# Expert loop: per-block up-projection weights fetched by VectorE into a two-slot SBUF buffer, TensorE then reading them at fixed addresses

A Trainium2 kernel in raw Bass, reviewed for correctness before it was run.

## The reference

~~~python
import numpy as np
import jax
import jax.numpy as jnp
def _softmax(x, axis=-1):
    return jax.nn.softmax(x, axis=axis)
def _gelu(x):
    return jax.nn.gelu(x, approximate=True)
def _silu(x):
    return jax.nn.silu(x)
def _sigmoid(x):
    return jax.nn.sigmoid(x)
def _layernorm(x, axis=-1, eps=1e-05):
    m = jnp.mean(x, axis=axis, keepdims=True)
    v = jnp.var(x, axis=axis, keepdims=True)
    return (x - m) / jnp.sqrt(v + eps)
def _scatter_add(tgt, idx, src, axis=0):
    return tgt.at[idx].add(src)
def _segment_sum(src, seg, n):
    return jax.ops.segment_sum(src, seg, n)
kernel_name = 'mk_flamingo_gated_d1_seqx_r8_6d6b5d'
def setup_inputs(seed: int=0):
    np.random.seed(seed)
    _w = jnp.asarray
    def _rec_inputs():
        import jax
        import jax.numpy as jnp
        _rk = jax.random.key(seed)
        x = 7.22e-05 + 1 * jax.random.normal(jax.random.fold_in(_rk, 1), (4, 256, 256), jnp.float32)
        _lenS = 256 - jax.random.randint(jax.random.fold_in(_rk, 7), (4,), 0, max(1, 256 // 4) + 1, jnp.int32)
        _lenS2 = 256 - jax.random.randint(jax.random.fold_in(_rk, 8), (4,), 0, max(1, 256 // 4) + 1, jnp.int32)
        _ctx_1024P = jax.random.normal(jax.random.fold_in(_rk, 11), (4, 16, 128), jnp.float32)
        _ctx_1024c = jax.random.dirichlet(jax.random.fold_in(_rk, 511), 0.3 * jnp.ones((16,), jnp.float32), (4, 256))
        _ctx_1024t = jnp.einsum('bsk,bkd->bsd', _ctx_1024c, _ctx_1024P)
        _ctx_1024t = _ctx_1024t * jax.lax.rsqrt(jnp.mean(jnp.square(_ctx_1024t)) + 1e-12) * 0.953939
        ctx_1024 = 2.81802e-05 + 1.00001 * (_ctx_1024t + 0.3 * jax.random.normal(jax.random.fold_in(_rk, 611), (4, 256, 128), jnp.float32))
        _g = jax.random.normal(jax.random.fold_in(_rk, 9001), (2, 1), jnp.float32)
        _g = jnp.sign(_g) * jnp.maximum(jnp.abs(_g), 1.0) + (_g == 0) * 1.0
        g_xattn = _g[0]
        g_ffn = _g[1]
        return (x, ctx_1024, g_xattn, g_ffn)
    x, ctx_1024, g_xattn, g_ffn = _rec_inputs()
    def _L0_xattn_setup():
        import jax, jax.numpy as jnp
        import numpy as np
        key = jax.random.key(seed)
        ks = jax.random.split(key, 6)
        B, L, N, C, D = (8, 64, 256, 128, 128)
        return {'teacher_logits': jax.random.normal(ks[0], (B, L, N), dtype=jnp.float32), 'teacher_features': jax.random.normal(ks[1], (B, N, C), dtype=jnp.float32), 'Wq': jax.random.normal(ks[2], (D, C), dtype=jnp.float32) * (1.0 / np.sqrt(C)), 'bq': jnp.zeros((D,), dtype=jnp.float32), 'Wk': jax.random.normal(ks[3], (D, C), dtype=jnp.float32) * (1.0 / np.sqrt(C)), 'bk': jnp.zeros((D,), dtype=jnp.float32)}
    _L0_xattn_all = _L0_xattn_setup()
    _L0_xattn_in = {k: v for k, v in _L0_xattn_all.items() if k in ('Wq', 'bq', 'Wk', 'bk')}
    del _L0_xattn_all
    def _L0_ffn_setup():
        import jax, jax.numpy as jnp
        import numpy as np
        TOP_K = 2
        def _gelu(v):
            return jax.nn.gelu(v, approximate=False)
        key = jax.random.key(seed)
        ks = jax.random.split(key, 7)
        B, T, D, I, E = (2, 256, 256, 1024, 8)
        s = 0.02
        return {'x': jax.random.normal(ks[0], (B, T, D), jnp.float32), 'rw1': jax.random.normal(ks[1], (D, D // 2), jnp.float32) * s, 'rw2': jax.random.normal(ks[2], (D // 2, E), jnp.float32) * s, 'w1': jax.random.normal(ks[3], (E, D, I), jnp.float32) * s, 'b1': jax.random.normal(ks[4], (E, I), jnp.float32) * s, 'w2': jax.random.normal(ks[5], (E, I, D), jnp.float32) * s, 'b2': jax.random.normal(ks[6], (E, D), jnp.float32) * s}
    _L0_ffn_all = _L0_ffn_setup()
    _L0_ffn_in = {k: v for k, v in _L0_ffn_all.items() if k in ('rw1', 'rw2', 'w1', 'b1', 'w2', 'b2')}
    del _L0_ffn_all
    return {'x': x, 'ctx_1024': ctx_1024, 'g_xattn': g_xattn, 'g_ffn': g_ffn, 'L0_xattn_Wq': _L0_xattn_in['Wq'], 'L0_xattn_bq': _L0_xattn_in['bq'], 'L0_xattn_Wk': _L0_xattn_in['Wk'], 'L0_xattn_bk': _L0_xattn_in['bk'], 'L0_ffn_rw1': _L0_ffn_in['rw1'], 'L0_ffn_rw2': _L0_ffn_in['rw2'], 'L0_ffn_w1': _L0_ffn_in['w1'], 'L0_ffn_b1': _L0_ffn_in['b1'], 'L0_ffn_w2': _L0_ffn_in['w2'], 'L0_ffn_b2': _L0_ffn_in['b2']}
def reference(x, ctx_1024, g_xattn, g_ffn, L0_xattn_Wq, L0_xattn_bq, L0_xattn_Wk, L0_xattn_bk, L0_ffn_rw1, L0_ffn_rw2, L0_ffn_w1, L0_ffn_b1, L0_ffn_w2, L0_ffn_b2):
    import jax
    import jax.numpy as jnp
    def _L0_xattn_ref(teacher_logits, teacher_features, Wq, bq, Wk, bk):
        import jax, jax.numpy as jnp
        import numpy as np
        query = jnp.einsum('bnc,dc->bnd', teacher_features, Wq) + bq
        key = jnp.einsum('bnc,dc->bnd', teacher_features, Wk) + bk
        energy = jnp.einsum('bnd,bmd->bnm', query, key)
        attention = jax.nn.softmax(energy, axis=-1)
        x_m = jnp.einsum('bln,bmn->blm', teacher_logits, attention)
        return x_m
    def _L0_ffn_ref(x, rw1, rw2, w1, b1, w2, b2):
        import jax, jax.numpy as jnp
        import numpy as np
        TOP_K = 2
        def _gelu(v):
            return jax.nn.gelu(v, approximate=False)
        logits = _gelu(x @ rw1) @ rw2
        probs = jax.nn.softmax(logits, axis=-1)
        wgt, idx = jax.lax.top_k(probs, TOP_K)
        E = w1.shape[0]
        out = jnp.zeros_like(x)
        for e in range(E):
            Ye = _gelu(x @ w1[e] + b1[e]) @ w2[e] + b2[e]
            Ce = _gelu(b1[e]) @ w2[e] + b2[e]
            for k in range(TOP_K):
                mask = idx[..., k] == e
                active = jnp.any(mask).astype(x.dtype)
                term = jnp.where(mask[..., None], Ye, Ce)
                out = out + active * wgt[..., k:k + 1] * term
        return out
    x = x + jnp.tanh(g_xattn[0]) * _L0_xattn_ref(_layernorm(x, axis=-1), ctx_1024, L0_xattn_Wq, L0_xattn_bq, L0_xattn_Wk, L0_xattn_bk)
    x = x + jnp.tanh(g_ffn[0]) * _L0_ffn_ref(_layernorm(x, axis=-1), L0_ffn_rw1, L0_ffn_rw2, L0_ffn_w1, L0_ffn_b1, L0_ffn_w2, L0_ffn_b2)
    return x
_drawn_inputs = setup_inputs
def setup_inputs(seed=0):
    import zlib
    import numpy as np
    out = dict(_drawn_inputs(seed))
    spreads = {'L0_xattn_bq': (0.0, 0.1), 'L0_xattn_bk': (0.0, 0.8)}
    factors = {'L0_ffn_rw1': 4.026,
     'L0_ffn_rw2': 4.023,
     'L0_ffn_w1': 3.576,
     'L0_ffn_b1': 8.0,
     'L0_ffn_w2': 3.378,
     'L0_ffn_b2': 4.822}
    for name, (base, spread) in spreads.items():
        noise = np.random.default_rng([zlib.crc32(name.encode()), seed]).standard_normal(out[name].shape)
        drawn = base * np.exp(spread * noise) if base else spread * noise
        out[name] = jnp.asarray(drawn.astype(out[name].dtype))
    for name, factor in factors.items():
        out[name] = (out[name] * factor).astype(out[name].dtype)
    return out
~~~

## The kernel before

This version passed the check below.

Parts that the change does not touch are left out, as marked.

~~~python
import concourse.bass as bass
from concourse import mybir
from contextlib import ExitStack
P = 128
B, L, D = 4, 256, 256
C = 128
TOK = B * L
T = TOK // P
N_EXP, HID, TOPK = 8, 1024, 2
DC = D // P
HC = HID // P
RH = 128
EPS = 1e-5
BLOCKS = (TOPK * TOK + N_EXP + N_EXP * (P - 1)) // P
ROWS_X = 1 + TOK + N_EXP
ZERO_TOKEN = 1 + TOK
SECOND = 2 * TOK
ROWS_Y = SECOND + TOK + 1
SKIP = 8 * TOK
QPE = 4
QUARTERS = QPE * N_EXP
QW = D * HID // P // 2
RING = 6
BIG = 1e30
C_ID, C_UP, C_IOTA = 0, P, 2 * P
C_DESC = 3 * P
C_LT = C_DESC + N_EXP
C_THR = C_LT + N_EXP * N_EXP
C_BLK = C_THR + N_EXP
C_TOK = C_BLK + BLOCKS
C_DUM = C_TOK + T
C_ALL = C_DUM + 1
def flamingo_moe_kernel(nc, x, ctx_in, g_x, g_f, Wq, bq, Wk, bk, rw1, rw2, w1, b1, w2, b2, consts, out):
    F32, F16, BF16, I32 = mybir.dt.float32, mybir.dt.float16, mybir.dt.bfloat16, mybir.dt.int32
    ALU = mybir.AluOpType
    ACT = mybir.ActivationFunctionType
    X = mybir.AxisListType.X
    ctx = ExitStack()
    with ctx:
        def sb(name, shape, dt):
            return ctx.enter_context(nc.sbuf_tensor(name, shape, dt))
        def sem(name):
            return ctx.enter_context(nc.semaphore(name))
        x_table = nc.dram_tensor("x_table", [ROWS_X, 2 * D], F16, kind="Internal").ap()
        y_table = nc.dram_tensor("y_table", [ROWS_Y, D], F32, kind="Internal").ap()
        w_hi = sb("w_hi", [P, QUARTERS, QW], F16)
        w_lo = sb("w_lo", [P, QUARTERS, QW], BF16)
        w1_hi, w1_lo = [w[:, :, :].rearrange("p (e q) n -> p e q n", q=QPE) for w in (w_hi, w_lo)]
        w2_hi, w2_lo = [w[:, :, :].rearrange("p (e j q) (c n) -> p e j (q c) n", j=2, q=2, n=D) for w in (w_hi, w_lo)]
        stage = sb("stage", [P, RING, QW], F32)
        y_in = stage[:, :, :].rearrange("p a (b n) -> p (a b) n", n=D)
        cst = sb("cst", [P, C_ALL], F32)
        xs = sb("xs", [P, T, D], F32)
        lnx = sb("lnx", [P, T, D], F32)
        cf = sb("cf", [P, T, C], F32)
        cfT = sb("cfT", [P, TOK], F32)
        qT = sb("qT", [P, TOK], F32)
        kT = sb("kT", [P, TOK], F32)
        prob = sb("prob", [P, 2, 2, L], F32)
        probT = sb("probT", [P, 2, 2, L], F32)
        lnT = sb("lnT", [P, 2, 2, L], F32)
        split = [v[:, :].bitcast(F16).rearrange("p (u j n) -> p u j n", u=2, j=2)[:, u]
                 for v in (cfT, probT[:, :, :, :].rearrange("p a b n -> p (a b n)")) for u in range(2)]
        xnT = kT[:, :].rearrange("p (u c n) -> p u c n", u=2, c=2)
        rh = qT[:, 0:2 * L].rearrange("p (u n) -> p u n", u=2)
        early = prob[:, :, :, :].rearrange("p a b n -> p (a b n)")
        wqk = early[:, 0:2 * C].rearrange("p (a n) -> p a n", a=2)
        wqkT = early[:, 2 * C:4 * C].rearrange("p (a n) -> p a n", a=2)
        b1r = early[0:HC * N_EXP, 4 * C:4 * C + P]
        rw1_s = sb("rw1_s", [P, DC, RH], F32)
        rw2_s = sb("rw2_s", [P, N_EXP], F32)
        b1T = sb("b1T", [P, HC * N_EXP], F32)
        cb = sb("cb", [2 * N_EXP, D], F32)
        bqk = sb("bqk", [P, 2], F32)
        gate = sb("gate", [P, 2], F32)
        tg = sb("tg", [P, 2], F32)
        bns = sb("bns", [P, T, 6], F32)
        mv = sb("mv", [P, T, 2], F32)
# ... lines 79 to 81 left out
        rinv = sb("rinv", [P, T], F32)
        ident16 = sb("ident16", [P, P], F16)
        identb = sb("identb", [P, P], BF16)
        upper16 = sb("upper16", [P, P], F16)
        ones16 = sb("ones16", [P, P], F16)
        iota16 = sb("iota16", [P, P], F16)
        col0 = sb("col0", [P, P], F16)
        te = [P, T, N_EXP]
        tmp = cf[:, :, :].rearrange("p t n -> p (t n)")
        TE = T * N_EXP
# ... lines 92 to 101 left out
        pick = sb("pick", [P, TOPK, T], F32)
        E16 = sb("E16", [P, TOPK, T, N_EXP], F16)
        M16 = sb("M16", [P, 2 * T - 1, N_EXP], F16)
        tot = sb("tot", [P, TOPK, N_EXP], F32)
        nexp = sb("nexp", [P, N_EXP], F32)
# ... lines 107 to 110 left out
        sbase = sb("sbase", [P, N_EXP], F32)
        slot = sb("slot", [P, TOPK * T], I32)
        blk_i = sb("blk_i", [P, TOPK * T], I32)
        r_i = sb("r_i", [P, TOPK * T], I32)
        blk_f = sb("blk_f", [P, TOPK * T], F32)
        r_f = sb("r_f", [P, TOPK * T], F32)
        scol = sb("scol", [P, 1], F32)
        dumb = sb("dumb", [P, BLOCKS], F16)
        oh = lnT[:, :, :, :].rearrange("p a b n -> p (a b n)").bitcast(F16)
        ohb = oh[:, 0:TOPK * T * BLOCKS].rearrange("p (k n) -> p k n", n=BLOCKS)
        ohc = oh[:, TOPK * T * BLOCKS:2 * TOPK * T * BLOCKS].rearrange("p (k n) -> p k n", n=BLOCKS)
        ohr = prob[:, :, :, :].rearrange("p a b n -> p (a b n)").bitcast(F16).rearrange(
            "p (k n) -> p k n", n=P)
        ebf = sb("ebf", [P, BLOCKS], F32)
        eb = sb("eb", [P, BLOCKS], I32)
        gidx = sb("gidx", [P, BLOCKS], I32)
        yidx = sb("yidx", [P, BLOCKS], I32)
        yt1 = sb("yt1", [P, BLOCKS], F32)
        yt2 = sb("yt2", [P, BLOCKS], F32)
        gcol = sb("gcol", [P, 2], I32)
        ycol = sb("ycol", [P, 2], I32)
        held = sb("held", [P, 1], F32)
        z = sb("z", [P, T], F32)
# ... lines 134 to 136 left out
        catT = kT[0:2 * N_EXP, :]
        xg = probT[:, :, :, :].rearrange("p a b n -> p (a b n)").bitcast(F16).rearrange(
            "p (u n) -> p u n", u=4)
        xT = cfT[:, 0:2 * D].bitcast(F16).rearrange("p (u n) -> p u n", u=2)
        lnx_flat = lnx[:, :, :].rearrange("p t n -> p (t n)")
        hidden = [lnx_flat[:, 0:HID], lnx_flat[:, HID:2 * HID]]
        h_hi = cf[:, :, :].rearrange("p t n -> p (t n)").bitcast(F16).rearrange(
            "p (u c n) -> p u c n", u=2, c=HC)
        h_lo = lnT[:, :, :, :].rearrange("p a b n -> p (a b n)").bitcast(BF16).rearrange(
            "p (u c n) -> p u c n", u=2, c=HC)
        ysb = qT[:, 2 * L:4 * L].rearrange("p (u n) -> p u n", u=2)
        zrow = lnT[0:N_EXP, 0, 0, :].bitcast(F16)
        bank = [ctx.enter_context(nc.psum_tensor(f"bank{i}", [P, 512], F32)) for i in range(8)]
        ident = cst[:, C_ID:C_ID + P]
        desc = cst[:, C_DESC:C_DESC + N_EXP]
        lt = cst[:, C_LT:C_LT + N_EXP * N_EXP].rearrange("p (a b) -> p a b", a=N_EXP)
        thr = cst[:, C_THR:C_THR + N_EXP]
        iota_b = cst[:, C_BLK:C_BLK + BLOCKS]
        tokp1 = cst[:, C_TOK:C_TOK + T]
        dcode = cst[:, C_DUM:C_DUM + 1]
        in_cst, in_ctx, in_wqk, in_x, in_gate = [sem(n) for n in ("in_cst", "in_ctx", "in_wqk", "in_x", "in_gate")]
        in_router, in_bias = sem("in_router"), sem("in_bias")
        in_w = [sem(f"in_w{r}") for r in range(RING)]
        hi_ready, lo_pool, lo_dve = sem("hi_ready"), sem("lo_pool"), sem("lo_dve")
        v_step = sem("v_step")
        small_ready, zero_ready, zero_sent = sem("small_ready"), sem("zero_ready"), sem("zero_sent")
        var_ready, std_ready, ln_ready = sem("var_ready"), sem("std_ready"), sem("ln_ready")
        tg_ready = sem("tg_ready")
        tr_w, tr_ctx = sem("tr_w"), sem("tr_ctx")
        wT_ready, ctxT_a, ctxT_v = sem("wT_ready"), sem("ctxT_a"), sem("ctxT_v")
        q_done, k_done, q_ready, k_ready = sem("q_done"), sem("k_done"), sem("q_ready"), sem("k_ready")
        energy, max_ready, exp_ready, prob_ready = sem("energy"), sem("max_ready"), sem("exp_ready"), sem("prob_ready")
        tr_ln, lnT_ready, tr_p, probT_ready = sem("tr_ln"), sem("lnT_ready"), sem("tr_p"), sem("probT_ready")
        mixed, x2_ready, xn_ready = sem("mixed"), sem("x2_ready"), sem("xn_ready")
        tr_xn, xnT_ready, rh_done, rh_ready, logits = sem("tr_xn"), sem("xnT_ready"), sem("rh_done"), sem("rh_ready"), sem("logits")
        split_ready, table_sent = sem("split_ready"), [sem("table_sent0"), sem("table_sent1")]
        choice_ready, counted, onehot_ready, codes_done, index_ready = [
            sem(n) for n in ("choice_ready", "counted", "onehot_ready", "codes_done", "index_ready")]
        dlg_ready, elg_ready, cat_ready = sem("dlg_ready"), sem("elg_ready"), sem("cat_ready")
        gcol_ready, ycol_ready = sem("gcol_ready"), sem("ycol_ready")
        gathered = [sem("gathered0"), sem("gathered1")]
        scattered = [sem("scattered0"), sem("scattered1")]
        tr_x, xT_ready, h_done, gelu_done, h_ready, y_done, y_ready = [
            sem(n) for n in ("tr_x", "xT_ready", "h_done", "gelu_done", "h_ready", "y_done", "y_ready")]
        tr_cat, catT_ready, in_cb, in_y, const_done, out_ready, out_sent = [
            sem(n) for n in ("tr_cat", "catT_ready", "in_cb", "in_y", "const_done", "out_ready", "out_sent")]
        def by_dve(q):
            return q % QPE == QPE - 1
        def low_done(q):
            mine = [k for k in range(q + 1) if by_dve(k) == by_dve(q)]
            return (lo_dve if by_dve(q) else lo_pool), len(mine)
        JN = BLOCKS // 2
        block = ctx.enter_context(nc.Block())
        @block.sync
        def _(sp):
            sp.dma_start(cst[:, :], consts).then_inc(in_cst, 16)
            sp.dma_start(cf[:, :, :], ctx_in.rearrange("b (j p) c -> p (b j) c", p=P)).then_inc(in_ctx, 16)
            sp.dma_start(xs[:, :, :], x.rearrange("b (j p) n -> p (b j) n", p=P)).then_inc(in_x, 16)
            sp.dma_start(rw1_s[:, :, :], rw1.rearrange("(d p) n -> p d n", p=P)).then_inc(in_router, 16)
            sp.dma_start(rw2_s[:, :], rw2).then_inc(in_router, 16)
            sp.dma_start(b1r, b1.rearrange("e (c p) -> (e c) p", p=P)).then_inc(in_bias, 16)
            sp.dma_start(cb[N_EXP:2 * N_EXP, :], b2).then_inc(in_bias, 16)
            for q in range(QUARTERS):
                if q >= RING:
                    sp.wait_ge(hi_ready, q - RING + 1)
                    sp.wait_ge(*low_done(q - RING))
                e, half = q // QPE, q % 2
                if q % QPE < 2:
                    src = w1[e, P * half:P * half + P, :]
                    dst = stage[:, q % RING, :]
                else:
                    src = w2[e, HID // 2 * half:HID // 2 * (half + 1), :].rearrange("(c p) n -> p c n", p=P)
                    dst = stage[:, q % RING, :].rearrange("p (c n) -> p c n", n=D)
                sp.dma_start(dst, src).then_inc(in_w[q % RING], 16)
            for u in range(2):
# ... lines 212 to 226 left out
        def _(pool):
            for q in range(QUARTERS):
                if not by_dve(q):
                    pool.wait_ge(hi_ready, q + 1)
                    nc.gpsimd.tensor_tensor(out=w_lo[:, q, :], in0=stage[:, q % RING, :], in1=w_hi[:, q, :],
                                            op=ALU.subtract).then_inc(lo_pool, 1)
            wait = pool.wait_ge
            def hold():
                nc.gpsimd.tensor_tensor(out=held[:, :], in0=cst[:, 0:1], in1=cst[:, 0:1], op=ALU.add)
            def gather(j, u):
                nc.gpsimd.tensor_copy(gcol[:, u:u + 1], gidx[:, bass.ds(2 * j + u, 1)]).then_inc(gcol_ready, 1)
                wait(gcol_ready, 2 * j + u + 1)
                hold()
                nc.gpsimd.indirect_dma_start(
                    out=xg[:, u, :], out_offset=None, in_=x_table,
                    in_offset=bass.IndirectOffsetOnAxis(ap=gcol[:, u:u + 1], axis=0)).then_inc(gathered[u], 16)
            def scatter(j, u):
                wait(y_ready, 2 * j + u + 1)
                nc.gpsimd.tensor_copy(ycol[:, u:u + 1], yidx[:, bass.ds(2 * j + u, 1)]).then_inc(ycol_ready, 1)
                wait(ycol_ready, 2 * j + u + 1)
                hold()
                nc.gpsimd.indirect_dma_start(
                    out=y_table, out_offset=bass.IndirectOffsetOnAxis(ap=ycol[:, u:u + 1], axis=0),
                    in_=ysb[:, u, :], in_offset=None, bounds_check=ROWS_Y - 1,
                    oob_is_err=False).then_inc(scattered[u], 16)
            pool.wait_ge(index_ready, 2)
            pool.wait_ge(in_cst, 16)
# ... lines 254 to 256 left out
            for u in range(2):
                gather(0, u)
            def pair(j, first=False, last=False):
                if not last:
                    for u in range(2):
                        wait(tr_x, 2 * j + u + 1)
                        wait(gathered[u], 16 * (j + 1))
                        gather(j + 1, u)
                if not first:
                    if not isinstance(j, int) or j > 1:
                        wait(scattered[1], 16 * (j - 1))
                    scatter(j - 1, 1)
# ... lines 269 to 278 left out
        def _(act):
# ... lines 280 to 285 left out
            def high(a, b):
                for q in range(a, b):
                    act.wait_ge(in_w[q % RING], 16 * (q // RING + 1))
                    nc.scalar.activation(w_hi[:, q, :], stage[:, q % RING, :], ACT.Copy).then_inc(hi_ready, 1)
            def stds(n):
                act.wait_ge(var_ready, n)
# ... lines 292 to 350 left out
            def gelus(j, u):
# ... lines 352 to 355 left out
                for half in range(2):
                    act.wait_ge(h_done, 2 * i + half + 1)
                    for c in range(4):
                        cc = 4 * half + c
# ... lines 360 to 369 left out
        def _(dve):
# ... lines 371 to 375 left out
            def low(q):
                dve.wait_ge(hi_ready, q + 1)
                nc.vector.tensor_tensor(out=w_lo[:, q, :], in0=stage[:, q % RING, :], in1=w_hi[:, q, :],
                                        op=ALU.subtract).then_inc(lo_dve, 1)
            def stats(t0, t1):
                for t in range(t0, t1):
                    last = nc.vector.bn_stats(bns[:, t, :], xs[:, t, :])
                return last
            def variances(last):
# ... lines 385 to 387 left out
                step(last)
                nc.vector.tensor_scalar(rstd[:, :], mv[:, :, 1], EPS, None, ALU.add).then_inc(var_ready, 1)
            def normalise(n, ready):
                dve.wait_ge(std_ready, n)
# ... lines 392 to 480 left out
            def t_bc(ap):
                return ap.unsqueeze(2).broadcast_to(te)
            dve.wait_ge(logits, B)
            lg_ps = bank[1][:, 0:T * N_EXP].rearrange("p (t e) -> p t e", t=T)
            step(nc.vector.tensor_copy(lg[:, :, :], lg_ps))
            for k in range(TOPK):
                src = lg[:, :, :] if k == 0 else lg2
                step(nc.vector.tensor_reduce(out=top[:, k, :], in_=src, axis=X, op=ALU.max))
                step(nc.vector.tensor_tensor(out=sc, in0=src, in1=t_bc(top[:, k, :]), op=ALU.is_equal))
# ... lines 490 to 504 left out
            ee = [P, N_EXP, N_EXP]
            step(nc.vector.tensor_tensor(out=ge[:, :, :], in0=nexp[:, :].unsqueeze(2).broadcast_to(ee),
                                         in1=thr.unsqueeze(1).broadcast_to(ee), op=ALU.is_ge))
            step(nc.vector.tensor_reduce(out=cnt[:, :], in_=ge[:, :, :], axis=X, op=ALU.add))
            step(nc.vector.tensor_scalar(cnt[:, :], cnt[:, :], 1.0, None, ALU.add))
            step(nc.vector.tensor_tensor(out=ge[:, :, :], in0=lt, in1=cnt[:, :].unsqueeze(1).broadcast_to(ee), op=ALU.mult))
            step(nc.vector.tensor_reduce(out=st_[:, :], in_=ge[:, :, :], axis=X, op=ALU.add))
            step(nc.vector.tensor_scalar(sbase[:, :], st_[:, :], float(P), 1.0, ALU.mult, ALU.add))
# ... lines 513 to 517 left out
            step(nc.vector.tensor_tensor(out=sp2, in0=e2,
                                         in1=slotb.rearrange("p t e -> p (t e)").unsqueeze(1).broadcast_to(kte),
                                         op=ALU.mult))
            step(nc.vector.tensor_reduce(out=r_f[:, :], in_=sprod.rearrange("p k t e -> p (k t) e"),
                                         axis=X, op=ALU.add))
            step(nc.vector.tensor_copy(slot[:, :], r_f[:, :]))
            nc.vector.tensor_scalar(blk_i[:, :], slot[:, :], 7, None, ALU.logical_shift_right)
            step(nc.vector.tensor_scalar(r_i[:, :], slot[:, :], P - 1, None, ALU.bitwise_and))
            nc.vector.tensor_copy(blk_f[:, :], blk_i[:, :])
            step(nc.vector.tensor_copy(r_f[:, :], r_i[:, :]))
            kb = [P, TOPK * T, BLOCKS]
            step(nc.vector.tensor_tensor(out=ohb[:, :, :], in0=iota_b.unsqueeze(1).broadcast_to(kb),
                                         in1=blk_f[:, :].unsqueeze(2).broadcast_to(kb), op=ALU.is_equal))
            for k in range(TOPK):
                nc.vector.tensor_tensor(out=ohc[:, k * T:(k + 1) * T, :], in0=ohb[:, k * T:(k + 1) * T, :],
                                        in1=tokp1.unsqueeze(2).broadcast_to([P, T, BLOCKS]), op=ALU.mult)
            step(nc.vector.tensor_tensor(out=ge[:, 0, :], in0=st_[:, :], in1=cst[:, C_ID:C_ID + N_EXP], op=ALU.mult))
            step(nc.vector.tensor_reduce(out=scol[:, :], in_=ge[:, 0, :], axis=X, op=ALU.add))
            nc.vector.tensor_scalar(dumb[:, :], iota_b, scol[:, :], dcode, ALU.is_equal, ALU.mult)
            for kt in range(TOPK * T):
                last = nc.vector.tensor_scalar(ohr[:, kt, :], iota16[:, :], r_f[:, kt:kt + 1], None, ALU.is_equal)
                last.then_inc(onehot_ready, 1)
            step(nc.vector.tensor_tensor(out=en[:, :], in0=st_[:, :], in1=cnt[:, :], op=ALU.add))
            be = [P, BLOCKS, N_EXP]
            step(nc.vector.tensor_tensor(out=ebge, in0=iota_b.unsqueeze(2).broadcast_to(be),
                                         in1=en[:, :].unsqueeze(1).broadcast_to(be), op=ALU.is_ge))
            step(nc.vector.tensor_reduce(out=ebf[:, :], in_=ebge, axis=X, op=ALU.add))
            nc.vector.tensor_scalar(eb[:, :], ebf[:, :], float(N_EXP - 1), None, ALU.min)
            dve.wait_ge(codes_done, 1)
            code = bank[0][:, 0:BLOCKS]
# ... lines 548 to 555 left out
            step(nc.vector.tensor_tensor(out=sp2, in0=e2,
                                         in1=elg[:, :, :].rearrange("p t e -> p (t e)").unsqueeze(1).broadcast_to(kte),
                                         op=ALU.mult))
            step(nc.vector.tensor_reduce(out=wk[:, :, :], in_=sprod, axis=X, op=ALU.add))
            step(nc.vector.scalar_tensor_tensor(out=wk[:, :, :], in0=wk[:, :, :], scalar=tg[:, 1:2],
                                                in1=z[:, :].unsqueeze(1).broadcast_to([P, TOPK, T]),
                                                op0=ALU.mult, op1=ALU.mult))
            step(nc.vector.tensor_scalar(act_f[:, :, :], tot[:, :, :], 0.0, None, ALU.is_gt))
            for k in range(TOPK):
                step(nc.vector.tensor_tensor(out=dcat[:, k, :, :], in0=e_bc(act_f[:, k, :]), in1=E16[:, k, :, :],
# ... lines 566 to 571 left out
            nc.vector.tensor_tensor(out=cat[:, :, N_EXP:2 * N_EXP], in0=sprod[:, 0, :, :], in1=sprod[:, 1, :, :],
                                    op=ALU.add).then_inc(cat_ready, 1)
            for q in range(3 * QPE - 1, QUARTERS, QPE):
                low(q)
            def xT_copy(j, u):
                i = 2 * j + u
                dve.wait_ge(tr_x, i + 1)
                if not isinstance(j, int) or j:
                    dve.wait_ge(h_done, 2 * i - 2)
                nc.vector.tensor_copy(xT[:, u, :].bitcast(I32),
                                      bank[2 + u][:, 0:D].bitcast(I32)).then_inc(xT_ready, 1)
            def hidden_split(j, u, half):
                i = 2 * j + u
                if half == 0 and (not isinstance(j, int) or j):
                    dve.wait_ge(y_done, i - 1)
                dve.wait_ge(gelu_done, 2 * i + half + 1)
                hs = hidden[u][:, 512 * half:512 * half + 512].rearrange("p (c n) -> p c n", n=P)
                hh, hl = h_hi[:, u, 4 * half:4 * half + 4, :], h_lo[:, u, 4 * half:4 * half + 4, :]
                nc.vector.tensor_copy(hh, hs).then_inc(h_ready, 1)
                dve.wait_ge(h_ready, 4 * i + 2 * half + 1)
                nc.vector.tensor_tensor(out=hl, in0=hs, in1=hh, op=ALU.subtract).then_inc(h_ready, 1)
            def y_copy(j, u):
                i = 2 * j + u
                dve.wait_ge(y_done, i + 1)
                if not isinstance(j, int) or j:
                    dve.wait_ge(scattered[u], 16 * j)
                nc.vector.tensor_copy(ysb[:, u, :], bank[4 + u][:, 0:D]).then_inc(y_ready, 1)
            xT_copy(0, 0)
            xT_copy(0, 1)
            hidden_split(0, 0, 0)
            xT_copy(1, 0)
            hidden_split(0, 0, 1)
            hidden_split(0, 1, 0)
            y_copy(0, 0)
            def pair(j, last=False):
                xT_copy(j, 1)
                hidden_split(j - 1, 1, 1)
                hidden_split(j, 0, 0)
                y_copy(j - 1, 1)
                if not last:
                    xT_copy(j + 1, 0)
                hidden_split(j, 0, 1)
                hidden_split(j, 1, 0)
                y_copy(j, 0)
            with dve.Fori(1, JN - 1) as j:
                pair(j)
            pair(JN - 1, last=True)
            hidden_split(JN - 1, 1, 1)
            y_copy(JN - 1, 1)
            dve.wait_ge(tr_cat, 1)
            for half in range(2):
                nc.vector.tensor_copy(catT[:, 512 * half:512 * half + 512],
                                      bank[half][0:2 * N_EXP, :]).then_inc(catT_ready, 1)
            for t in range(T):
                if t % (T // 2) == 0:
                    dve.wait_ge(in_y, 32 * (2 * t // T + 1))
                if t % 2 == 0:
                    dve.wait_ge(const_done, t // 2 + 1)
                step(nc.vector.scalar_tensor_tensor(out=y_in[:, t, :], in0=y_in[:, t, :], scalar=wk[:, 0, t:t + 1],
                                                    in1=bank[(6, 7, 2, 3)[t // 2]][:, (t % 2) * D:(t % 2 + 1) * D],
                                                    op0=ALU.mult, op1=ALU.add))
                nc.vector.scalar_tensor_tensor(out=y_in[:, t, :], in0=y_in[:, T + t, :], scalar=wk[:, 1, t:t + 1],
                                               in1=y_in[:, t, :], op0=ALU.mult, op1=ALU.add).then_inc(out_ready, 1)
        @block.tensor
        def _(pe):
            mm, tr = nc.tensor.matmul, nc.tensor.transpose
            e_bank = [1, 2, 0, 7]
            pe.wait_ge(in_cst, 16)
            pe.wait_ge(in_wqk, 64)
            pe.wait_ge(in_bias, 32)
# ... lines 642 to 650 left out
            for h in range(2):
                if h == 0:
                    pe.wait_ge(ctxT_v, 1)
                else:
                    pe.wait_ge(ctxT_a, 1)
                mm(bank[3 + h][:, :], wqkT[:, 0, :], cfT[:, 512 * h:512 * h + 512], start=True, stop=True).then_inc(q_done, 1)
                mm(bank[5 + h][:, :], wqkT[:, 1, :], cfT[:, 512 * h:512 * h + 512], start=True, stop=True).then_inc(k_done, 1)
            def energies(b):
                pe.wait_ge(q_ready, b // 2 + 1)
# ... lines 660 to 662 left out
                for j in range(2):
                    last = mm(bank[e_bank[b]][:, L * j:L * j + L], qT[:, L * b + P * j:L * b + P * j + P],
                              kT[:, L * b:L * b + L], start=True, stop=True)
                last.then_inc(energy, 1)
# ... lines 667 to 680 left out
            def mix(b):
                pe.wait_ge(lnT_ready, b + 1)
                pe.wait_ge(probT_ready, b + 1)
                for j in range(2):
                    for c in range(2):
                        last = mm(bank[3 + b][:, L * j:L * j + L], lnT[:, b % 2, c, P * j:P * j + P],
                                  probT[:, b % 2, c, :], start=(c == 0), stop=(c == 1))
                last.then_inc(mixed, 1)
# ... lines 689 to 709 left out
            def router_hidden(b):
                pe.wait_ge(xnT_ready, b + 1)
                pe.wait_ge(x2_ready, b + 1)
                for c in range(DC):
                    last = mm(bank[3 + b][:, 0:L], rw1_s[:, c, :], xnT[:, b % 2, c, :], start=(c == 0), stop=(c == DC - 1))
                last.then_inc(rh_done, 1)
            def router_logits(b):
                pe.wait_ge(rh_ready, b + 1)
                for j in range(2):
                    t = 2 * b + j
                    last = mm(bank[1][:, t * N_EXP:(t + 1) * N_EXP], rh[:, b % 2, P * j:P * j + P], rw2_s[:, :],
                              start=True, stop=True)
                last.then_inc(logits, 1)
# ... lines 723 to 737 left out
            m2 = M16[:, :, :].rearrange("p t e -> p (t e)")
            mm(bank[2][:, P:2 * P], ones16[:, :], E16[:, :, :, :].rearrange("p k t e -> p (k t e)"), start=True, stop=True)
            mm(bank[2][:, 0:n], upper16[:, :], m2[:, (T - 1) * N_EXP:(2 * T - 1) * N_EXP], start=True, stop=False)
            for s in range(1, T):
                last = mm(bank[2][:, 0:n], ones16[:, :], m2[:, (T - 1 - s) * N_EXP:(2 * T - 1 - s) * N_EXP],
                          start=False, stop=(s == T - 1))
            last.then_inc(counted, 1)
            pe.wait_ge(onehot_ready, 1)
            mm(bank[0][:, 0:BLOCKS], col0[:, :], dumb[:, :], start=True, stop=False)
            for kt in range(TOPK * T):
                pe.wait_ge(onehot_ready, kt + 1)
                mm(bank[0][:, 0:BLOCKS], ohr[:, kt, :], ohc[:, kt, :], start=False, stop=(kt == TOPK * T - 1))
            for kt in range(T, TOPK * T):
                last = mm(bank[0][:, BLOCKS:2 * BLOCKS], ohr[:, kt, :], ohb[:, kt, :], start=(kt == T),
                          stop=(kt == TOPK * T - 1))
            last.then_inc(codes_done, 1)
            pe.wait_ge(index_ready, 2)
            def tokens_tr(j, u):
                pe.wait_ge(gathered[u], 16 * (j + 1))
                for c in range(2 * DC):
                    if c < DC:
                        last = tr(bank[2 + u][:, :].bitcast(F16)[:, P * c:P * c + P], xg[:, u, P * c:P * c + P], ident16[:, :])
                    else:
                        last = tr(bank[2 + u][:, :].bitcast(BF16)[:, P * c:P * c + P],
                                  xg[:, u, P * c:P * c + P].bitcast(BF16), identb[:, :])
                last.then_inc(tr_x, 1)
            def expert_of(i):
                return pe.value_load(eb[0:1, bass.ds(i, 1)], min_val=0, max_val=N_EXP - 1)
            experts = [pe.alloc_register(f"expert_{n}") for n in ("before", "even", "odd")]
            def load_experts(j):
                for k, r in enumerate(experts):
                    pe.load(r, eb[0:1, bass.ds(2 * j - 1 + k, 1)])
            def up(i, u, e, c):
                if c == 0:
                    pe.wait_ge(xT_ready, i + 1)
                xh = xT[:, u, 0:D].rearrange("p (d n) -> p d n", d=DC)
                xl = xT[:, u, D:2 * D].bitcast(BF16).rearrange("p (d n) -> p d n", d=DC)
                o = bank[(0 if u == 0 else 6) + c // 4][:, (c % 4) * P:(c % 4 + 1) * P]
                cs = slice(c * P, (c + 1) * P)
                for d in range(DC):
                    mm(o, w1_hi[:, bass.ds(e, 1), d, cs], xh[:, d, :], start=(d == 0), stop=False)
                    mm(o, w1_hi[:, bass.ds(e, 1), d, cs], xl[:, d, :], start=False, stop=False)
                    last = mm(o, w1_lo[:, bass.ds(e, 1), d, cs], xh[:, d, :], start=False, stop=(d == DC - 1))
                if c % 4 == 3:
                    last.then_inc(h_done, 1)
            def down(i, u, e, c):
                if c % 4 == 0:
                    pe.wait_ge(h_ready, 4 * i + c // 2 + 2)
                o = bank[4 + u][:, 0:D]
                mm(o, h_hi[:, u, c, :], w2_hi[:, bass.ds(e, 1), 1, c, :], start=(c == 0), stop=False)
                mm(o, h_hi[:, u, c, :], w2_lo[:, bass.ds(e, 1), 1, c, :], start=False, stop=False)
                last = mm(o, h_lo[:, u, c, :], w2_hi[:, bass.ds(e, 1), 1, c, :], start=False, stop=(c == HC - 1))
                if c == HC - 1:
                    last.then_inc(y_done, 1)
            tokens_tr(0, 0)
            pe.wait_ge(*low_done(QPE - 1))
            pe.wait_ge(*low_done(QPE - 2))
            tokens_tr(0, 1)
            e0 = expert_of(0)
            for c in range(HC):
                up(0, 0, e0, c)
            pe.wait_ge(*low_done(2 * QPE - 1))
            pe.wait_ge(*low_done(2 * QPE - 2))
            tokens_tr(1, 0)
            e1 = expert_of(1)
            for c in range(HC):
                up(1, 1, e1, c)
                down(0, 0, e0, c)
            pe.wait_ge(*low_done(QUARTERS - 1))
            pe.wait_ge(*low_done(QUARTERS - 2))
            def pair(j, last=False):
                i = 2 * j
                ea, eb_, ec = [pe.snap(r, min_val=0, max_val=N_EXP - 1) for r in experts]
                tokens_tr(j, 1)
                for c in range(HC):
                    up(i, 0, eb_, c)
                    down(i - 1, 1, ea, c)
                if not last:
                    load_experts(j + 1)
                    tokens_tr(j + 1, 0)
                for c in range(HC):
                    up(i + 1, 1, ec, c)
                    down(i, 0, eb_, c)
            load_experts(1)
            with pe.Fori(1, JN - 1) as j:
                pair(j)
            pair(JN - 1, last=True)
            el = expert_of(BLOCKS - 1)
            for c in range(HC):
                down(BLOCKS - 1, 1, el, c)
            pe.wait_ge(cat_ready, 1)
            pe.wait_ge(gelu_done, 2 * BLOCKS)
            pe.wait_ge(xT_ready, BLOCKS)
            for t in range(T):
                last = tr(bank[t // 4][0:2 * N_EXP, P * (t % 4):P * (t % 4) + P], cat[:, t, :], ident)
            last.then_inc(tr_cat, 1)
            pe.wait_ge(catT_ready, 2)
            pe.wait_ge(in_cb, 16)
            for t in range(T):
                o = bank[(6, 7, 2, 3)[t // 2]][:, (t % 2) * D:(t % 2 + 1) * D]
                mm(o, catT[:, P * t:P * t + P], cb[:, :], start=True, stop=False)
                last = mm(o, ident, xs[:, t, :], start=False, stop=True)
                if t % 2:
                    last.then_inc(const_done, 1)
_INS = ['x', 'ctx_1024', 'g_xattn', 'g_ffn', 'L0_xattn_Wq', 'L0_xattn_bq', 'L0_xattn_Wk', 'L0_xattn_bk',
        'L0_ffn_rw1', 'L0_ffn_rw2', 'L0_ffn_w1', 'L0_ffn_b1', 'L0_ffn_w2', 'L0_ffn_b2']
def shape_constants():
    import numpy as np
    c = np.zeros((P, C_ALL), np.float32)
    p = np.arange(P)
    c[:, C_ID:C_ID + P] = np.eye(P)
    c[:, C_UP:C_UP + P] = p[:, None] < p[None, :]
    c[:, C_IOTA:C_IOTA + P] = p[None, :]
    c[:, C_DESC:C_DESC + N_EXP] = N_EXP - np.arange(N_EXP)
    e = np.arange(N_EXP)
    c[:, C_LT:C_LT + N_EXP * N_EXP] = (e[None, :] < e[:, None]).reshape(-1)
    c[:, C_THR:C_THR + N_EXP] = P * (1 + e)
    c[:, C_BLK:C_BLK + BLOCKS] = np.arange(BLOCKS)
    c[:, C_TOK:C_TOK + T] = 1 + p[:, None] + P * np.arange(T)[None, :]
    c[:N_EXP, C_DUM] = ZERO_TOKEN + e
    return c
def kernel(**inputs):
    import numpy as _np
    import concourse.bacc as _bacc
    from concourse import mybir as _mybir
    from concourse.bass_utils import run_bass_kernel_spmd as _run
    nc = _bacc.Bacc("TRN2", target_bir_lowering=False, num_devices=1)
    arrays, args = {}, []
    for name in _INS:
        a = _np.ascontiguousarray(inputs[name])
        arrays[f"in_{name}"] = a
        args.append(nc.dram_tensor(f"in_{name}", a.shape, _mybir.dt.from_np(a.dtype), kind="ExternalInput").ap())
    a = shape_constants()
    arrays["in_consts"] = a
    args.append(nc.dram_tensor("in_consts", a.shape, _mybir.dt.from_np(a.dtype), kind="ExternalInput").ap())
    args.append(nc.dram_tensor("out_0", (B, L, D), _mybir.dt.float32, kind="ExternalOutput").ap())
# ... lines 874 to 877 left out
~~~

## The change

In the steady-state expert loop, TensorE should no longer address the up-projection weights through a register-held expert number. For each block from 2 on, VectorE loads the expert number and copies that expert's high and low halves of w1, as int32 words, into one of two slots laid over the weight staging ring, which is idle by then. TensorE waits on a new semaphore, `w1_fetched`, and issues `up` with static operands. The down projection keeps its dynamic addressing, so only two expert registers remain on TensorE.

~~~diff
--- before.py
+++ after.py
@@ -47,8 +47,12 @@
         w_lo = sb("w_lo", [P, QUARTERS, QW], BF16)
         w1_hi, w1_lo = [w[:, :, :].rearrange("p (e q) n -> p e q n", q=QPE) for w in (w_hi, w_lo)]
         w2_hi, w2_lo = [w[:, :, :].rearrange("p (e j q) (c n) -> p e j (q c) n", j=2, q=2, n=D) for w in (w_hi, w_lo)]
         stage = sb("stage", [P, RING, QW], F32)
+        w1_words = [w[:, :, :].bitcast(mybir.dt.int32).rearrange("p (e q) n -> p e (q n)", q=QPE) for w in (w_hi, w_lo)]
+        w1f = stage[:, 0:4, :].rearrange("p (u h) n -> p u h n", u=2)
+        w1f_hi = [w1f[:, u, 0, :].bitcast(F16).rearrange("p (d n) -> p d n", d=DC) for u in range(2)]
+        w1f_lo = [w1f[:, u, 1, :].bitcast(BF16).rearrange("p (d n) -> p d n", d=DC) for u in range(2)]
         y_in = stage[:, :, :].rearrange("p a (b n) -> p (a b) n", n=D)
         cst = sb("cst", [P, C_ALL], F32)
         xs = sb("xs", [P, T, D], F32)
         lnx = sb("lnx", [P, T, D], F32)
@@ -172,8 +176,9 @@
         split_ready, table_sent = sem("split_ready"), [sem("table_sent0"), sem("table_sent1")]
         choice_ready, counted, onehot_ready, codes_done, index_ready = [
             sem(n) for n in ("choice_ready", "counted", "onehot_ready", "codes_done", "index_ready")]
         dlg_ready, elg_ready, cat_ready = sem("dlg_ready"), sem("elg_ready"), sem("cat_ready")
+        w1_fetched = sem("w1_fetched")
         gcol_ready, ycol_ready = sem("gcol_ready"), sem("ycol_ready")
         gathered = [sem("gathered0"), sem("gathered1")]
         scattered = [sem("scattered0"), sem("scattered1")]
         tr_x, xT_ready, h_done, gelu_done, h_ready, y_done, y_ready = [
@@ -595,23 +600,36 @@
                 dve.wait_ge(y_done, i + 1)
                 if not isinstance(j, int) or j:
                     dve.wait_ge(scattered[u], 16 * j)
                 nc.vector.tensor_copy(ysb[:, u, :], bank[4 + u][:, 0:D]).then_inc(y_ready, 1)
+            def fetch_w1(i, u):
+                e = dve.value_load(eb[0:1, bass.ds(i, 1)], min_val=0, max_val=N_EXP - 1)
+                if not isinstance(i, int) or i > 3:
+                    dve.wait_ge(h_done, 2 * i - 2)
+                for h in range(2):
+                    nc.vector.tensor_copy(w1f[:, u, h, :].bitcast(I32).unsqueeze(1),
+                                          w1_words[h][:, bass.ds(e, 1), 0:QW]).then_inc(w1_fetched, 1)
             xT_copy(0, 0)
             xT_copy(0, 1)
             hidden_split(0, 0, 0)
             xT_copy(1, 0)
             hidden_split(0, 0, 1)
+            dve.wait_ge(*low_done(QUARTERS - 2))
+            dve.wait_ge(lo_dve, N_EXP)
+            fetch_w1(2, 0)
             hidden_split(0, 1, 0)
             y_copy(0, 0)
             def pair(j, last=False):
                 xT_copy(j, 1)
                 hidden_split(j - 1, 1, 1)
+                fetch_w1(2 * j + 1, 1)
                 hidden_split(j, 0, 0)
                 y_copy(j - 1, 1)
                 if not last:
                     xT_copy(j + 1, 0)
                 hidden_split(j, 0, 1)
+                if not last:
+                    fetch_w1(2 * j + 2, 0)
                 hidden_split(j, 1, 0)
                 y_copy(j, 0)
             with dve.Fori(1, JN - 1) as j:
                 pair(j)
@@ -762,23 +780,29 @@
                                   xg[:, u, P * c:P * c + P].bitcast(BF16), identb[:, :])
                 last.then_inc(tr_x, 1)
             def expert_of(i):
                 return pe.value_load(eb[0:1, bass.ds(i, 1)], min_val=0, max_val=N_EXP - 1)
-            experts = [pe.alloc_register(f"expert_{n}") for n in ("before", "even", "odd")]
+            experts = [pe.alloc_register(f"expert_{n}") for n in ("before", "even")]
             def load_experts(j):
                 for k, r in enumerate(experts):
                     pe.load(r, eb[0:1, bass.ds(2 * j - 1 + k, 1)])
             def up(i, u, e, c):
                 if c == 0:
                     pe.wait_ge(xT_ready, i + 1)
+                    if e is None:
+                        pe.wait_ge(w1_fetched, 2 * i - 2)
                 xh = xT[:, u, 0:D].rearrange("p (d n) -> p d n", d=DC)
                 xl = xT[:, u, D:2 * D].bitcast(BF16).rearrange("p (d n) -> p d n", d=DC)
                 o = bank[(0 if u == 0 else 6) + c // 4][:, (c % 4) * P:(c % 4 + 1) * P]
                 cs = slice(c * P, (c + 1) * P)
                 for d in range(DC):
-                    mm(o, w1_hi[:, bass.ds(e, 1), d, cs], xh[:, d, :], start=(d == 0), stop=False)
-                    mm(o, w1_hi[:, bass.ds(e, 1), d, cs], xl[:, d, :], start=False, stop=False)
-                    last = mm(o, w1_lo[:, bass.ds(e, 1), d, cs], xh[:, d, :], start=False, stop=(d == DC - 1))
+                    if e is None:
+                        wh, wl = w1f_hi[u][:, d, cs], w1f_lo[u][:, d, cs]
+                    else:
+                        wh, wl = w1_hi[:, bass.ds(e, 1), d, cs], w1_lo[:, bass.ds(e, 1), d, cs]
+                    mm(o, wh, xh[:, d, :], start=(d == 0), stop=False)
+                    mm(o, wh, xl[:, d, :], start=False, stop=False)
+                    last = mm(o, wl, xh[:, d, :], start=False, stop=(d == DC - 1))
                 if c % 4 == 3:
                     last.then_inc(h_done, 1)
             def down(i, u, e, c):
                 if c % 4 == 0:
@@ -806,18 +830,18 @@
             pe.wait_ge(*low_done(QUARTERS - 1))
             pe.wait_ge(*low_done(QUARTERS - 2))
             def pair(j, last=False):
                 i = 2 * j
-                ea, eb_, ec = [pe.snap(r, min_val=0, max_val=N_EXP - 1) for r in experts]
+                ea, eb_ = [pe.snap(r, min_val=0, max_val=N_EXP - 1) for r in experts]
                 tokens_tr(j, 1)
                 for c in range(HC):
-                    up(i, 0, eb_, c)
+                    up(i, 0, None, c)
                     down(i - 1, 1, ea, c)
                 if not last:
                     load_experts(j + 1)
                     tokens_tr(j + 1, 0)
                 for c in range(HC):
-                    up(i + 1, 1, ec, c)
+                    up(i + 1, 1, None, c)
                     down(i, 0, eb_, c)
             load_experts(1)
             with pe.Fori(1, JN - 1) as j:
                 pair(j)
~~~

## The check

The check is the build for the chip, then a run in the instruction-level simulator with its race detector on. The run must end, and the outputs must be finite and agree with the reference within bounds. The ways it can end:

A. it passes
B. a data race: two accesses to the same memory (SBUF, PSUM or DRAM) that nothing orders, a PSUM bank conflict among them
C. a semaphore race: a wait that different increments can meet, or an increment or clear that is not ordered with a wait and can change what the wait sees
D. deadlock or hang: instructions wait on each other for ever, whether the build finds the cycle, the simulator stops, or the run times out
E. NaN or inf turns up in an output or on the way
F. wrong values: finite, but they differ from the reference by more than the check allows
G. a read of memory that was never written or still holds another tile's data, or an access out of bounds
H. the build refuses the kernel: no space, an operand or instruction that the hardware rules do not allow, or a check of the builder such as low-precision accumulation
I. the chip stops the program with an error

## The review, before the run

**Reuse of `stage` (most exposed).** `w1f` covers ring slots 0 to 3. Slots 0 and 1 hold u=0, slots 2 and 3 hold u=1.
- The earlier users are the weight DMAs, ScalarE's `high`, and the `low` subtractions on GpSimd and VectorE.
- Before the first fetch VectorE runs `dve.wait_ge(*low_done(QUARTERS - 2))`, which is `lo_pool >= 24`. There are 32 - 8 = 24 GpSimd quarters, so that is all of them.
- It then runs `dve.wait_ge(lo_dve, N_EXP)`. Quarters 3, 7, ..., 31 make 8, so that is also all of them.
- Each low waited for `hi_ready`, and each high waited for `in_w`, so the DMA writes and ScalarE reads are ordered transitively. The same waits order the writes of `w_hi` and `w_lo` before the fetch reads them.

**`y_in` over the same bytes.** Its 16 used rows of 256 floats fill exactly slots 0 to 3.
- The SP load is in omitted lines, but it must follow the scatters into `y_table`.
- A scatter waits for `y_ready`, and `y_copy` waits for `y_done`. `down(22)` at c=7 is issued after `up(23)` at c=7. Even a wait on `scattered[0]` alone would therefore cover the last `w1f` read.

**Counts of `w1_fetched`.** Two increments per block, starting at block 2, give 2i-2 after block i. `up` waits for `2 * i - 2`: 2 for block 2, 4 for block 3, 44 for block 23.
- Fetch order is 2, then 2j+1 and 2j+2 in each pair. The last pair fetches only 23. TensorE uses 2 to 23 in that order.
- All increments come from VectorE in program order, so no other increment can satisfy a wait.

**Overwriting a slot.** Block i overwrites the slot of block i-2. `h_done` reaches 2(i-2)+2 = 2i-2 at that block's last matmul, and `fetch_w1` waits for exactly this.
- For i=3 in the loop the wait is 4, meaning blocks 0 and 1. It is unneeded but harmless.
- Block 2 has no `w1f` predecessor and rightly skips the wait.

**Deadlock.** Each looped fetch waits on a value that an `xT_copy` just before it already required: 4j for u=1 and 4j+2 for u=0. It therefore adds no new blocking condition.
- `up(2)` needs the fetch placed after `hidden_split(0, 0, 1)`, which depends only on `up(0)`.
- `up(2j+1)` needs a fetch that follows `hidden_split(j-1, 1, 1)`, which depends on `up(2j-1)`.
- All GpSimd lows precede the first gather, so the `lo_pool` wait cannot be circular.

**Layout.** `w1_words` is [128, 8, 2048] int32. Words 0:1024 of an expert are quarters 0 and 1, which are the two D halves of w1.
- `w1f_hi[u]` views 1024 words as [2, 1024] fp16, matching `w1_hi[:, e, d, n]`. h=0 is high fp16 and h=1 is low bf16. Every word is written before it is read.

**Bit exactness.** VectorE computes in fp32, so an int32 copy deserves suspicion. The passing version already moves packed fp16/bf16 bits this way in `xT_copy`. The Trainium skill's VectorE page also offers int32 reinterpretation as a copy trick.

**Expert number on VectorE.** `eb` is written by VectorE without its own increment. Later `step(...)` waits complete before the first `value_load`. The code already relies on this for `blk_i`, read after the step on `r_i`.

**TensorE registers.** `load_experts` still loads 2j-1 and 2j. `ea` and `eb_` are snapped before the reload, as before. The odd expert is read as "before" in the next pair, and `el` covers block 23.

**Build.** There is no new SBUF, and one more semaphore makes roughly 80. The copy's shapes are [128, 1, 1024] on both sides. The widening bitcast of a 3-D access pattern and a register-held slice on VectorE have no visible precedent in this kernel.

Least trust goes to the `stage` overlay, because SP's final load is not shown, followed by that bitcast.

A 88%, B 4%, C 1%, D 1%, E 0.5%, F 2%, G 0.5%, H 2.5%, I 0.5%.

Forecast: A.

## The result

The version passed the check.

## Which parts matter

Each of these was run through the same check:

- the change without its part at lines 604 to 609 (from `hidden_split(0, 1, 0)`) of the kernel before: deadlocked ("DeadlockException: Deadlock detected! / simulate(): machine quiescent with 20 timeline(s) still parked — deadlock: /   core 0 I-1190: parked on SemWait { wait: SyncWait { sync_type: semaphore, id: 170, ant_name: Some("gelu_done"), wait_mode: sem_ge_reg, wait_value: None, wait_reg: Some("DVE_tmp_1187") }, receive_overhead_ns: 7 }")

## Why

**Order of fetch and use.** This is what the run with a part left out decides. Its range, lines 604 to 609 of the kernel before, spans two insertion points: the two low waits with `fetch_w1(2, 0)`, and `fetch_w1(2 * j + 1, 1)` in `pair`. With both gone, only `fetch_w1(2 * j + 2, 0)` is left to raise `w1_fetched`.

Take VectorE in `pair(1)`. `xT_copy(1, 1)` and `hidden_split(0, 1, 1)` need block 3's token transposes, which TensorE issues before `up(2)`, and the `up` results of blocks 0 and 1 alone, which do not use `w1f`. Then `hidden_split(1, 0, 0)` has i = 2 and waits for `gelu_done` >= 5. In `gelus`, ScalarE waits `h_done, 2 * i + half + 1`, which is 5 for that half. The fifth `h_done` comes from `up(2)` at c = 3.

TensorE reaches `up(2)` and waits for `w1_fetched` >= 2, which is still 0. The remaining fetch stands after `hidden_split(j, 0, 1)`, later in VectorE's own code. VectorE therefore waits, through ScalarE, for TensorE, and TensorE waits for VectorE. The message names `gelu_done` with a register wait value, which fits a VectorE wait inside the loop. It does not name the trip.

In the full version each fetch comes before any VectorE wait that depends on the `up` it feeds. `fetch_w1(2, 0)` precedes `pair(1)`, and `fetch_w1(2 * j + 1, 1)` precedes any wait on the result of `up(2j+1)`.

**Counts.** BLOCKS is 24, so blocks 2 to 23 are fetched, with two increments each, for 44 in all. `pe.wait_ge(w1_fetched, 2 * i - 2)` asks for 2 at block 2 and 44 at block 23. A wait one half too low would let `up` start before the bf16 half has landed (not run).

**Slot reuse.** `dve.wait_ge(h_done, 2 * i - 2)` holds until block i-2, the last reader of that slot, has finished. `xT_copy` earlier in the same trip already waits for the same number: 4j for the odd block and 4j+2 for the even one. This guard therefore has a second line behind it. Dropping it alone was not run.

**Overlay on `stage`.** `dve.wait_ge(*low_done(QUARTERS - 2))` asks for 24 GpSimd quarters, and `dve.wait_ge(lo_dve, N_EXP)` for 8 VectorE ones, 32 together. Each low follows its `hi_ready`, and that follows the DMA into its ring slot. The GpSimd lows also precede the first gather in GpSimd's code, and that gather first waits on the `gcol_ready` of a later GpSimd `tensor_copy`, so `xT_copy(0, 0)` already implies they are complete. The left-out run stopped on a deadlock, so it does not show whether these waits are needed.

**`y_in` on the same bytes.** Its 16 used rows fill ring slots 0 to 3. SP's load is in lines left out. The pass shows only that the race detector found no conflict with `w1f`.

**Layout and numbers.** `w1_words` holds 2048 int32 words per expert. The slice `0:QW` takes quarters 0 and 1, which are the two D halves of w1. The slot views `w1f_hi` and `w1f_lo` read them back as `[d, n]` in fp16 and bf16. The passing outputs agree with that. A slice at `QW` or beyond would have fetched w2 (not run).

**Not settled.** Whether both removed insertions are needed separately, and whether the new `h_done` and low waits do any work of their own, is not shown.

## On a chip

The fetch copies packed fp16 and bf16 bits as int32. The Trainium skill's VectorE page says integer operands are converted to fp32, yet also recommends an int32 reinterpretation for copies, and the kernel already used such a copy in `xT_copy`; bit-exactness on silicon is not run. The skill's SBUF page says VectorE copies in a 2-port mode lock GpSimd out of the shared port, so the new copies may delay the gathers' descriptors, which this check does not judge.

## The review in hindsight

The review was right, and the step that decided it was tying three things together: 2i-2 increments after block i, a matching `w1_fetched` wait in `up`, and a fetch order that follows TensorE's order of use. Its deadlock paragraph named the dependency that matters: "`up(2)` needs the fetch placed after `hidden_split(0, 0, 1)`, which depends only on `up(0)`." The left-out run confirms that dependency from the other side. Without the early fetches, VectorE parks on `gelu_done` before it can release TensorE.

It also saw that each looped fetch waits for a value `xT_copy` had already required, so the added `h_done` wait cannot create a cycle. It gave least trust to the `stage` overlay because SP's final load is not printed. The pass reported no fault there. The widening bitcast and the register-held slice on VectorE, which it listed as build risks, were accepted.

## What to carry to other kernels

When one engine takes over preparing operands for another, check at least three things. Each wait's number must be one that is reached only after the operand it guards is written, a slot must not be overwritten before its last reader has finished, and each preparation must stand, in the preparer's own code, before any wait that depends on the consumer's use of that operand. Follow that dependency through third engines: here VectorE's wait on `gelu_done` reaches through ScalarE to the `up` that needs VectorE's fetch. Count out the first trip by hand, since the blocks before the loop may not use the new buffer.
